# A change to a kernel

A Trainium2 kernel in Tile. Each change is traced through the code before it is run; then its result is given, and at the end why.

## The kernel

This version passes the check below.

~~~python
from contextlib import ExitStack
import concourse.bass as bass
import concourse.tile as tile
from concourse import mybir
from concourse.masks import make_identity
from concourse._compat import with_exitstack
F32 = mybir.dt.float32
BF16 = mybir.dt.bfloat16
FP8 = mybir.dt.float8e3
I32 = mybir.dt.int32
U32 = mybir.dt.uint32
AF = mybir.ActivationFunctionType
ALU = mybir.AluOpType
AX = mybir.AxisListType
P = 128
N_TOK, TOK_D = 32, 300
N_MH, EMB = 20, 64
ROW = EMB + 1
D1, D2, D3 = 1024, 512, 256
TOK_GROUP = 2
TOK_LAG = 3
TOK_BUFS = 8
WAKE = 16
BLOCK = 512
LAYER_TILES = 2
HALF = P // 2
N_SMALL = 3 * N_MH + 4
ONEHOT = 6
SPLIT = 7
PART = 3 * SPLIT
STEPS = -(-HALF // ONEHOT)
TABLE_PACE = 1.3
LAYER_TIME = 2.5
SMALL = ("o4", "e1", "e2", "e3", "o1", "o2", "o3")
WIDE_IN_FRONT = ("mh1", "mh3", "oh2")
G_COLS = 7 * ROW
IDX_MH = N_TOK
IDX_COLS = N_TOK + N_SMALL
@with_exitstack
def kernel_body(
    ctx: ExitStack,
    tc: tile.TileContext,
    idx: bass.AP,
    word: bass.AP,
    mh1: bass.AP,
    mh2: bass.AP,
    mh3: bass.AP,
    oh1: bass.AP,
    oh2: bass.AP,
    oh3: bass.AP,
    oh4: bass.AP,
    w1: bass.AP,
    b1: bass.AP,
    w2: bass.AP,
    b2: bass.AP,
    w3: bass.AP,
    b3: bass.AP,
    wd: bass.AP,
    bd: bass.AP,
    out: bass.AP,
):
    nc = tc.nc
    B = out.shape[0]
    NSUB, N = BLOCK // P, LAYER_TILES * P
    M1, M2, M3 = D1 // P, D2 // P, D3 // P
    tables = {"o4": oh4, "e1": mh1, "e2": mh2, "e3": mh3, "o1": oh1, "o2": oh2, "o3": oh3}
    slices, n_h = {}, 0
    for f in SMALL:
        n = -(-tables[f].shape[0] // P)
        slices[f] = (n_h, n_h + n)
        n_h += n
    tokp = ctx.enter_context(tc.tile_pool(name="tok", bufs=TOK_BUFS))
    const = ctx.enter_context(tc.tile_pool(name="const", bufs=1))
    idxp = ctx.enter_context(tc.tile_pool(name="idx", bufs=3))
    keyp = ctx.enter_context(tc.tile_pool(name="keys", bufs=1))
    scp = ctx.enter_context(tc.tile_pool(name="sc", bufs=2))
    ohp = ctx.enter_context(tc.tile_pool(name="onehot", bufs=2))
    cp = ctx.enter_context(tc.tile_pool(name="counts", bufs=2))
    gp = ctx.enter_context(tc.tile_pool(name="g", bufs=2))
    wp = ctx.enter_context(tc.tile_pool(name="wide", bufs=4))
    xsp = ctx.enter_context(tc.tile_pool(name="x_small", bufs=3))
    xtp = ctx.enter_context(tc.tile_pool(name="x_tok", bufs=2))
    hp = ctx.enter_context(tc.tile_pool(name="h", bufs=1))
    ps_h = ctx.enter_context(tc.tile_pool(name="ps_h", bufs=2, space=bass.MemoryType.PSUM))
    ps_c = ctx.enter_context(tc.tile_pool(name="ps_c", bufs=1, space=bass.MemoryType.PSUM))
    ps_g = ctx.enter_context(tc.tile_pool(name="ps_g", bufs=1, space=bass.MemoryType.PSUM))
    ps_v = ctx.enter_context(tc.tile_pool(name="ps_v", bufs=1, space=bass.MemoryType.PSUM))
    chunk_rows = [
        [(300, 428)],
        [(428, 556)],
        [(556, 684)],
        [(684, 748), (256, 300)],
        [(0, 128)],
        [(128, 256)],
    ]
    chunk_k = [sum(b - a for a, b in rows) for rows in chunk_rows]
    NK = len(chunk_rows)
    ident = const.tile([P, P], F32, name="ident")
    make_identity(nc, ident)
    ident_bf = const.tile([P, P], BF16, name="ident_bf")
    nc.vector.tensor_copy(ident_bf, ident)
    scale = const.tile([P, 3], F32, name="scale")
    nc.vector.memset(scale, 1.0)
    nc.vector.memset(scale[:, 0:1], 1.0 / N_MH)
    nc.vector.memset(scale[0:EMB, 1:2], 1.0 / N_MH)
    own = ps_v.tile([P, 512], F32, name="own")
    tok_sum = own[:, 128 : 128 + TOK_D]
    iota_i = keyp.tile([P, n_h], I32, name="iota_i", tag="low")
    nc.gpsimd.iota(iota_i, pattern=[[1, n_h]], base=0, channel_multiplier=0)
    iota_s = keyp.tile([P, n_h], BF16, name="iota_s", tag="keys")
    nc.vector.tensor_copy(iota_s, iota_i)
    nc.vector.tensor_copy(own[:, 0 : n_h // 2], iota_s.bitcast(F32))
    iota = own[:, 0 : n_h // 2].bitcast(BF16)
    first = const.tile([P, 2, N_SMALL], I32, name="first")
    lookups = [("e1", N_MH), ("e2", N_MH), ("e3", N_MH), ("o1", 1), ("o2", 1), ("o3", 1), ("o4", 1)]
    at = 0
    for f, n in lookups:
        nc.vector.memset(first[:, :, at : at + n], slices[f][0])
        at += n
    terms = const.tile([P, n_h, 3 * ROW], BF16, name="terms")
    twice = const.tile([P, P], F32, name="twice")
    nc.vector.tensor_single_scalar(twice, ident, 2.0, op=ALU.mult)
    minus = const.tile([P, P], BF16, name="minus")
    nc.vector.tensor_single_scalar(minus, ident, -1.0, op=ALU.mult)
    def load_tables(part0, tag):
        raw = hp.tile([P, PART, ROW], F32, name="raw", tag=tag)
        for f in SMALL:
            table, (h0, h1) = tables[f], slices[f]
            full, rest = divmod(table.shape[0], P)
            a, b = max(h0, part0), min(h0 + full, part0 + PART)
            if a < b:
                nc.sync.dma_start(
                    out=raw[:, a - part0 : b - part0, :],
                    in_=table[(a - h0) * P : (b - h0) * P, :].rearrange("(h p) d -> p h d", p=P),
                )
            if rest and part0 <= h0 + full < part0 + PART:
                nc.vector.memset(raw[:, h0 + full - part0, :], 0.0)
                nc.sync.dma_start(out=raw[0:rest, h0 + full - part0, :], in_=table[full * P :, :])
        return raw
    def convert_tables():
        tags = ("even", "odd")
        parts = range(0, n_h, PART)
        raws = [load_tables(parts[k], tags[k]) for k in range(2)]
        yield
        pieces = []
        for k, part0 in enumerate(parts):
            for at in range(part0, min(part0 + PART, n_h), SPLIT):
                pieces.append((k, at, min(at + SPLIT, part0 + PART, n_h)))
        def term(p, c):
            _, a, b = pieces[p]
            return terms[:, a:b, c * ROW : (c + 1) * ROW]
        def rows(p):
            k, a, b = pieces[p]
            return raws[k][:, a - parts[k] : b - parts[k], :]
        def make(p, c):
            if c == 0:
                nc.scalar.activation(term(p, 0), rows(p), AF.Copy, scale=2.0)
                return
            _, a, b = pieces[p]
            left = ps_h.tile([P, SPLIT, ROW], F32, name="left", tag="ph")[:, 0 : b - a, :]
            nc.tensor.matmul(left, twice, rows(p), start=True, stop=False)
            for k in range(c):
                nc.tensor.matmul(left, minus, term(p, k), start=False, stop=(k == c - 1))
            nc.scalar.activation(term(p, c), left, AF.Copy)
        for step in range(len(pieces) + 2):
            for c in (2, 1, 0):
                if 0 <= step - c < len(pieces):
                    make(step - c, c)
            k, _, b = pieces[min(max(step - 2, 0), len(pieces) - 1)]
            if step >= 2 and b in parts and k + 2 < len(parts):
                raws.append(load_tables(parts[k + 2], tags[k % 2]))
            yield 1
    w1_sb = const.tile([P, NK, D1], F32, name="w1_sb")
    w2_sb = const.tile([P, M1, D2], F32, name="w2_sb")
    w3_sb = const.tile([P, M2, D3], F32, name="w3_sb")
    wd_sb = const.tile([P, M3], F32, name="wd_sb")
    b1_sb = const.tile([P, M1], F32, name="b1_sb")
    b2_sb = const.tile([P, M2], F32, name="b2_sb")
    b3_sb = const.tile([P, M3], F32, name="b3_sb")
    bd_sb = const.tile([1, 1], F32, name="bd_sb")
    def load_weights():
        for k, rows in enumerate(chunk_rows):
            at = 0
            for a, b in rows:
                nc.sync.dma_start(out=w1_sb[at : at + b - a, k, :], in_=w1[a:b, :])
                at += b - a
        nc.sync.dma_start(out=w2_sb, in_=w2.rearrange("(k p) m -> p k m", p=P))
        nc.sync.dma_start(out=w3_sb, in_=w3.rearrange("(k p) m -> p k m", p=P))
        for sb, dram in ((wd_sb, wd), (b1_sb, b1), (b2_sb, b2), (b3_sb, b3), (bd_sb, bd)):
            nc.sync.dma_start(out=sb, in_=dram)
    n_groups = N_TOK // TOK_GROUP
    n_all = B // P * n_groups + TOK_LAG
    sums_of = {}
    token_indices = {}
    def add_up(t, q, rows):
        a, b = rows[:, 0:TOK_D], rows[:, TOK_D : 2 * TOK_D]
        if q == 0:
            nc.vector.tensor_add(tok_sum, a, b)
        else:
            nc.vector.tensor_add(tok_sum, tok_sum, a)
            to = tok_sum
            if q == n_groups - 1:
                to = sums_of[t] = gp.tile([P, TOK_D], F32, name="g_tok")
            nc.vector.tensor_add(to, tok_sum, b)
    def tokens():
        under_way = []
        for n in range(n_all):
            if n < n_all - TOK_LAG:
                t, q = divmod(n, n_groups)
                it = token_indices[t // NSUB][:, t % NSUB, :].bitcast(U32)
                rows = tokp.tile([P, TOK_GROUP * TOK_D], F32, name="tok_rows")
                for r in range(TOK_GROUP):
                    j = q * TOK_GROUP + r
                    nc.gpsimd.indirect_dma_start(
                        out=rows[:, r * TOK_D : (r + 1) * TOK_D],
                        out_offset=None,
                        in_=word,
                        in_offset=bass.IndirectOffsetOnAxis(ap=it[:, j : j + 1], axis=0),
                    )
                under_way.append((t, q, rows))
            if n >= TOK_LAG:
                add_up(*under_way.pop(0))
            yield 1
    def load_indices(blk):
        b0 = blk * BLOCK
        it = idxp.tile([P, NSUB, N_TOK], I32, name="it")
        nc.sync.dma_start(
            out=it, in_=idx[b0 : b0 + BLOCK, 0:N_TOK].rearrange("(s p) c -> p s c", p=P)
        )
        ix = keyp.tile([P, NSUB // 2, 2, N_SMALL], I32, name="ix")
        for s in range(NSUB):
            nc.sync.dma_start(
                out=ix[(s % 2) * HALF : (s % 2 + 1) * HALF, s // 2],
                in_=idx[b0 + s * P : b0 + (s + 1) * P, IDX_MH:IDX_COLS].rearrange(
                    "(f p) c -> p f c", p=HALF
                ),
            )
        token_indices[blk] = it
        return ix
    def lookup_keys(ix):
        pairs = NSUB // 2
        low = keyp.tile([P, pairs, 2, N_SMALL], I32, name="low", tag="low")
        nc.vector.tensor_single_scalar(low, ix, P - 1, op=ALU.bitwise_and)
        nc.vector.tensor_single_scalar(ix, ix, 7, op=ALU.logical_shift_right)
        keys = keyp.tile([P, pairs, 2, 2 * N_SMALL], BF16, name="keys", tag="keys")
        for r in range(pairs):
            view = keys[:, r].rearrange("p w (f c) -> p w f c", f=2)
            nc.vector.tensor_copy(view[:, 0], low[:, r])
            nc.vector.tensor_add(view[:, 1], ix[:, r], first)
        return keys
    def key_columns(keys):
        pairs = NSUB // 2
        pk = ps_h.tile([P, pairs, 2, P], BF16, name="pk", tag="ph")
        for r in range(pairs):
            for w in range(2):
                nc.tensor.transpose(pk[:, r, w, :], keys[:, r, w, :], ident_bf)
        sc = scp.tile([P, pairs, 2, 2, HALF, 2], BF16, name="sc")
        n = pairs * 2 * P
        nc.vector.tensor_copy(
            sc.rearrange("p r w t b d -> p (r w t b) d"),
            pk.rearrange("p r w b -> p (r w b)").unsqueeze(2).to_broadcast([P, n, 2]),
        )
        return sc
    def one_hots(sc, s, i):
        b = i * ONEHOT
        rows = min(ONEHOT, HALF - b)
        row1 = ohp.tile([P, ONEHOT, P], BF16, name="row1")
        slice1 = ohp.tile([P, ONEHOT, n_h], BF16, name="slice1")
        for w, (one, n) in enumerate(((row1, P), (slice1, n_h))):
            shape = [P, rows, n // 2, 2]
            nc.vector.tensor_tensor(
                one[:, 0:rows, :].rearrange("p i (n d) -> p i n d", d=2),
                iota[:, 0:n].rearrange("p (n d) -> p n d", d=2).unsqueeze(1).to_broadcast(shape),
                sc[:, s // 2, w, s % 2, b : b + rows, :].unsqueeze(2).to_broadcast(shape),
                ALU.is_equal,
            )
        return row1, slice1
    def counts(cnt, hot, i):
        b = i * ONEHOT
        rows = min(ONEHOT, HALF - b)
        n = rows // 2
        pc = ps_c.tile([P, 2, 2, 512], F32, name="pc")
        for k in range(rows):
            for f in range(2):
                half = slice(f * HALF, (f + 1) * HALF)
                at = k % n * n_h
                nc.tensor.matmul(
                    pc[:, f, k // n, at : at + n_h],
                    hot[0][half, k, :],
                    hot[1][half, k, :],
                    start=True,
                    stop=True,
                )
        nc.scalar.activation(
            cnt[:, :, b : b + rows, :].rearrange("l f (g k) h -> l f g (k h)", g=2),
            pc[:, :, :, 0 : n * n_h],
            AF.Copy,
            scale=0.5,
            saturate=False,
        )
    def small_sums(g, cnt):
        by_slice = cnt.rearrange("l f p h -> l (f p) h")
        for i in (0, 2, 4, 6):
            pair = SMALL[i : i + 2]
            pg = ps_g.tile([P, 2, 3 * ROW], F32, name="pg")
            for j, f in enumerate(pair):
                h0, h1 = slices[f]
                for h in range(h0, h1):
                    nc.tensor.matmul(
                        pg[:, j, :], by_slice[:, :, h], terms[:, h, :], start=(h == h0), stop=(h == h1 - 1)
                    )
                    yield 1
            at = i * ROW
            n = len(pair)
            nc.vector.tensor_reduce(
                g[:, at : at + n * ROW].rearrange("p (f d) -> p f d", f=n),
                pg[:, 0:n, :].rearrange("p f (c d) -> p f d c", c=3),
                AX.X,
                ALU.add,
            )
            yield None
    def wide_term(g):
        wide = wp.tile([P, 1], F32, name="wide")
        nc.vector.tensor_reduce(
            wide,
            g[:, EMB : EMB + 6 * ROW].rearrange("p (c d) -> p c d", d=2 * ROW)[:, :, 0:2],
            AX.XY,
            ALU.add,
        )
        nc.vector.tensor_add(g[:, EMB : EMB + 1], wide, g[:, G_COLS - 1 : G_COLS])
    class Block:
        def __init__(self, first, n):
            self.first, self.n, self.missing = first, n * P, 2 * n
            self.small = xsp.tile([P, 4, N], F32, name="x_small")
            self.wide = wp.tile([1, N], F32, name="wide_row")
            self.tok = None
        def columns(self, t):
            return slice((t - self.first) * P, (t - self.first + 1) * P)
        def add_small(self, t, g):
            at = self.columns(t)
            pt = ps_h.tile([P, 4, P], F32, name="pt", tag="ph")
            nc.tensor.transpose(pt[:, 3, :], g[:, 0:P], ident)
            for k in range(3):
                c = (1 + 2 * k) * ROW + 1
                nc.tensor.transpose(pt[:, k, :], g[:, c : c + P], ident)
            nc.vector.tensor_tensor(
                self.small[:, 0:3, at], pt[:, 0:3, :], scale.unsqueeze(2).to_broadcast([P, 3, P]), ALU.mult
            )
            nc.vector.tensor_copy(self.small[0:EMB, 3, at], pt[0:EMB, 3, :])
            nc.vector.tensor_copy(self.wide[:, at], pt[EMB : EMB + 1, 3, :])
        def add_tokens(self, t, g):
            if self.tok is None:
                self.tok = xtp.tile([P, 2, N], F32, name="x_tok")
            at = self.columns(t)
            rest = TOK_D - 2 * P
            pt = ps_h.tile([P, 3, P], F32, name="pt", tag="ph")
            for k in range(2):
                nc.tensor.transpose(pt[:, k, :], g[:, k * P : (k + 1) * P], ident)
            nc.tensor.transpose(pt[0 : EMB + rest, 2, :], g[:, TOK_D - rest - EMB : TOK_D], ident)
            nc.vector.tensor_single_scalar(self.tok[:, :, at], pt[:, 0:2, :], 1.0 / N_TOK, op=ALU.mult)
            nc.vector.tensor_single_scalar(
                self.small[EMB : EMB + rest, 3, at], pt[EMB : EMB + rest, 2, :], 1.0 / N_TOK, op=ALU.mult
            )
        def chunk(self, k):
            x = self.small[:, k, :] if k < 4 else self.tok[:, k - 4, :]
            return x[: chunk_k[k], 0 : self.n]
    def layer(dst, weights, bias, srcs, n_out):
        n = srcs[0].shape[-1]
        for m in range(n_out):
            ph = ps_h.tile([P, N], F32, name="ph", tag="ph")
            for k, src in enumerate(srcs):
                nc.tensor.matmul(
                    ph[:, 0:n],
                    weights[: src.shape[0], k, m * P : (m + 1) * P],
                    src,
                    start=(k == 0),
                    stop=(k == len(srcs) - 1),
                )
                if k < len(srcs) - 1:
                    yield 1
            nc.scalar.activation(dst[:, m, 0:n], ph[:, 0:n], AF.Relu, bias=bias[:, m : m + 1])
            yield 1
        yield None
    def mlp(block):
        n = block.n
        h1 = hp.tile([P, M1, N], F32, name="h1", tag="odd")
        yield from layer(h1, w1_sb, b1_sb, [block.chunk(k) for k in range(NK)], M1)
        h2 = hp.tile([P, M2, N], F32, name="h2", tag="even")
        yield from layer(h2, w2_sb, b2_sb, [h1[:, k, 0:n] for k in range(M1)], M2)
        h3 = hp.tile([P, M3 + 1, N], F32, name="h3", tag="odd")
        yield from layer(h3, w3_sb, b3_sb, [h2[:, k, 0:n] for k in range(M2)], M3)
        po = ps_h.tile([1, N], F32, name="po", tag="ph")
        for k in range(M3):
            nc.tensor.matmul(
                po[:, 0:n], wd_sb[:, k : k + 1], h3[:, k, 0:n], start=(k == 0), stop=(k == M3 - 1)
            )
        y = h3[0:1, M3, 0:n]
        nc.vector.tensor_add(y, po[:, 0:n], block.wide[:, 0:n])
        nc.scalar.activation(y, y, AF.Sigmoid, bias=bd_sb)
        b0 = block.first * P
        nc.sync.dma_start(out=out[b0 : b0 + n, :].rearrange("n o -> o n"), in_=y)
        yield M3
    class Paced:
        def __init__(self, gen, size=1):
            self.gen, self.size, self.done = gen, size, 0
        def to(self, size):
            begun = self.done
            while self.done < size:
                work = next(self.gen, self)
                if work is self or (work is None and self.done > begun):
                    return
                self.done += (work or 0) * self.size
        def finish(self):
            for _ in self.gen:
                pass
    def sums_by_step(gen):
        done, n_pairs = 0, 4
        n_first = slices["e1"][1] - slices["o4"][0]
        n_second = slices["e3"][1] - slices["e2"][0]
        for i in range(STEPS):
            steps = STEPS - (n_pairs - 1)
            upto = n_first + -(-n_second * i // steps)
            for work in gen:
                if work is None:
                    break
                done += work
                if n_first < done < n_first + n_second and done == upto:
                    break
            yield done
    tiles = B // P
    n_steps = tiles * STEPS + WAKE
    mlp_work = NK * M1 + M1 * M2 + M2 * M3 + M3
    sizes = [LAYER_TILES] * (tiles // LAYER_TILES - 1) + [1] * LAYER_TILES
    ends = [n for k, size in enumerate(sizes) for n in [sum(sizes[: k + 1])] * size]
    block_of, waiting = {}, []
    def ready(t):
        return max(-(-(n_groups * (t + 1) + TOK_LAG) * n_steps // n_all) + 1, (t + 2) * STEPS + 1)
    def transpose(add, t, g):
        if t not in block_of:
            n = ends[t] - t
            block = Block(t, n)
            block_of.update({t + k: block for k in range(n)})
        block = block_of[t]
        add(block, t, g)
        block.missing -= 1
        return None if block.missing else block
    ctx.enter_context(tc.manual_schedule())
    ix = load_indices(0)
    toks = Paced(tokens())
    tables_on_chip = convert_tables()
    next(tables_on_chip)
    tables_on_chip = Paced(tables_on_chip)
    sc = key_columns(lookup_keys(ix))
    hot = one_hots(sc, 0, 0)
    layers, before, g = None, None, None
    for step in range(n_steps):
        t, i = divmod(step, STEPS)
        s = t % NSUB
        if i == 0:
            if g is not None:
                wide_term(g)
                waiting.append((step + 1, Block.add_small, t - 2, g))
            sums = g = None
            if 1 <= t <= tiles:
                g = gp.tile([P, G_COLS], F32, name="g")
                sums = sums_by_step(small_sums(g, cnt))
            if t < tiles:
                if s == 0 and t:
                    sc = next_sc
                cnt = cp.tile([P, 2, HALF, n_h], FP8, name="cnt", tag="counts")
        if t < tiles:
            hot_now = hot
            if s == 1 and i == 0 and t + NSUB < tiles:
                ix = load_indices(t // NSUB + 1)
            if s == 2 and i == 0 and t + NSUB < tiles + 1:
                next_keys = lookup_keys(ix)
            if i < STEPS - 1:
                hot = one_hots(sc, s, i + 1)
            elif t + 1 < tiles:
                hot = one_hots(next_sc if s == NSUB - 1 else sc, (s + 1) % NSUB, 0)
            counts(cnt, hot_now, i)
            tables_on_chip.to(TABLE_PACE * (step - 2))
            if t == 1 and i == STEPS - 1:
                load_weights()
        if waiting and step >= waiting[0][0]:
            block = transpose(*waiting.pop(0)[1:])
            if block:
                if layers:
                    layers.finish()
                layers = Paced(mlp(block), LAYER_TIME * block.n / P)
                last = block.first + block.n // P
                begin, left = step, (ready(ends[last] - 1) if last < tiles else n_steps) - step
        known = set(sums_of)
        toks.to(n_all * (step + 1) / n_steps)
        for k in set(sums_of) - known:
            waiting.append((step + 2, Block.add_tokens, k, sums_of.pop(k)))
        if s == 2 and i == 1 and t + NSUB < tiles + 1:
            next_sc = key_columns(next_keys)
        ahead = 0
        if sums:
            done = next(sums)
            ahead = n_h * (i + 1) / STEPS - done
        if layers:
            layers.to(mlp_work * layers.size * (step + 1 - begin) / left + ahead)
    layers.finish()
    for _, *what in waiting:
        block = transpose(*what)
    Paced(mlp(block)).finish()
def kernel(**inputs):
    import numpy as np
    import concourse.bacc as bacc
    from concourse.bass_utils import run_bass_kernel_spmd
    a = {k: np.asarray(v) for k, v in inputs.items()}
    def w(name):
        return a["L0_rec_" + name]
    batch = a["r_token_idx"].shape[0]
    indices = [a["r_token_idx"], a["r_mh1_idx"], a["r_mh2_idx"], a["r_mh3_idx"]]
    indices += [a[f"r_oh{i}_idx"][:, None] for i in (1, 2, 3, 4)]
    laid = {"idx": np.concatenate(indices, axis=1), "word_emb": w("word_emb")}
    for t in ("mh1", "mh2", "mh3", "oh1", "oh2", "oh3", "oh4"):
        row = [w("emb_" + t), w("wide_" + t)]
        laid[t] = np.concatenate(row[::-1] if t in WIDE_IN_FRONT else row, axis=1)
    for i in (1, 2, 3):
        laid[f"W{i}"] = w(f"W{i}")
        laid[f"b{i}"] = w(f"b{i}").reshape(-1, P).T
    laid["Wd"] = w("Wd").reshape(-1, P).T
    laid["bd"] = w("bd").reshape(1, 1)
    nc = bacc.Bacc("TRN2", target_bir_lowering=False, num_devices=1)
    arrays, args = {}, []
    for name, x in laid.items():
        x = np.ascontiguousarray(x)
        arrays[f"in_{name}_dram"] = x
        args.append(
            nc.dram_tensor(
                f"in_{name}_dram", x.shape, mybir.dt.from_np(x.dtype), kind="ExternalInput"
            ).ap()
        )
    args.append(nc.dram_tensor("out_0_dram", (batch, 1), F32, kind="ExternalOutput").ap())
    with tile.TileContext(nc) as tc:
        kernel_body(tc, *args)
    r = run_bass_kernel_spmd(nc, [arrays], core_ids=[0])
    return r.results[0]["out_0_dram"]
~~~

## The check

Each version is built for the chip and then run in the instruction-level simulator with its race detector on. The run must end, and the outputs must be finite and agree with the reference within bounds. A version can fail by a data race, a semaphore race, a deadlock, NaN or inf, wrong values, a read of memory that it has not written, or a refusal by the build. The simulator fills memory that was never written with NaN and refuses most reads of bytes that still belong to an earlier tile. Tile gives a tile its slot at its first write; tiles of one tag take their slots in the order in which the code first writes them, while other ready work may be reordered; a deadlock over slots is found when the kernel is built. The race detector takes semaphore waits and drains, with what follows from them, as order. Queue order serves between TensorE's matmuls and transposes, except in the row-tile case below; on another engine it does not order a compute instruction's write after an earlier compute instruction's read, whatever the distance. It also counts as data races, when nothing orders them, two engines on one PSUM bank and 32-partition quadrant, reads included; two matmuls from different row tiles of one tiling mode into one bank and quadrant; and two Pool instructions in which different Q7 cores both read or both write the same 16 partitions, the cores being counted from each operand's start partition. A wait on an engine's compute instruction covers its earlier compute instructions. Most reads of SBUF or PSUM bytes last written under another tensor's name are refused, padding included.

## Change 1, to the kernel above

~~~diff
--- before.py
+++ after.py
@@ -19,10 +19,10 @@
 D1, D2, D3 = 1024, 512, 256
 TOK_GROUP = 2
 TOK_LAG = 3
-TOK_BUFS = 8
+TOK_BUFS = 6
 WAKE = 16
 BLOCK = 512
-LAYER_TILES = 2
+LAYER_TILES = 3
 HALF = P // 2
 N_SMALL = 3 * N_MH + 4
 ONEHOT = 6
@@ -77,8 +77,8 @@
     ohp = ctx.enter_context(tc.tile_pool(name="onehot", bufs=2))
     cp = ctx.enter_context(tc.tile_pool(name="counts", bufs=2))
     gp = ctx.enter_context(tc.tile_pool(name="g", bufs=2))
-    wp = ctx.enter_context(tc.tile_pool(name="wide", bufs=4))
-    xsp = ctx.enter_context(tc.tile_pool(name="x_small", bufs=3))
+    wp = ctx.enter_context(tc.tile_pool(name="wide", bufs=3))
+    xsp = ctx.enter_context(tc.tile_pool(name="x_small", bufs=2))
     xtp = ctx.enter_context(tc.tile_pool(name="x_tok", bufs=2))
     hp = ctx.enter_context(tc.tile_pool(name="h", bufs=1))
     ps_h = ctx.enter_context(tc.tile_pool(name="ps_h", bufs=2, space=bass.MemoryType.PSUM))
@@ -118,9 +118,9 @@
         nc.vector.memset(first[:, :, at : at + n], slices[f][0])
         at += n
     terms = const.tile([P, n_h, 3 * ROW], BF16, name="terms")
-    twice = const.tile([P, P], F32, name="twice")
+    twice = xtp.tile([P, P], F32, name="twice", tag="x_tok")
     nc.vector.tensor_single_scalar(twice, ident, 2.0, op=ALU.mult)
-    minus = const.tile([P, P], BF16, name="minus")
+    minus = xtp.tile([P, P], BF16, name="minus", tag="x_tok")
     nc.vector.tensor_single_scalar(minus, ident, -1.0, op=ALU.mult)
     def load_tables(part0, tag):
         raw = hp.tile([P, PART, ROW], F32, name="raw", tag=tag)
@@ -350,7 +350,7 @@
             nc.vector.tensor_copy(self.wide[:, at], pt[EMB : EMB + 1, 3, :])
         def add_tokens(self, t, g):
             if self.tok is None:
-                self.tok = xtp.tile([P, 2, N], F32, name="x_tok")
+                self.tok = xtp.tile([P, 2, N], F32, name="x_tok", tag="x_tok")
             at = self.columns(t)
             rest = TOK_D - 2 * P
             pt = ps_h.tile([P, 3, P], F32, name="pt", tag="ph")
@@ -430,7 +430,8 @@
     tiles = B // P
     n_steps = tiles * STEPS + WAKE
     mlp_work = NK * M1 + M1 * M2 + M2 * M3 + M3
-    sizes = [LAYER_TILES] * (tiles // LAYER_TILES - 1) + [1] * LAYER_TILES
+    sizes = [LAYER_TILES] * (tiles // LAYER_TILES - 1) + [2, 1, 1, 1]
+    assert sum(sizes) == tiles
     ends = [n for k, size in enumerate(sizes) for n in [sum(sizes[: k + 1])] * size]
     block_of, waiting = {}, []
     def ready(t):
~~~

### Trace

1. Hunks in order:
   - TOK_BUFS goes from 8 to 6 (pool `tok`), and LAYER_TILES from 2 to 3, so `N` is 384. That touches x_small, wide_row, x_tok, h1, h2, h3, ph and po.
   - `wide` bufs goes from 4 to 3, and `x_small` bufs from 3 to 2.
   - `twice` and `minus` move from `const` into pool `xtp`, tag "x_tok", bufs=2.
   - Block.tok gets the explicit tag "x_tok", which was already its default.
   - `sizes` ends with [2, 1, 1, 1], and an assert is added.

2. PSUM shapes. `ph` [P, 384] F32 is 1536 bytes and `po` the same, each in one 2 KiB bank. `pt` and `pk` are unchanged. The banks are 2 for ps_h, 4 for `pc`, 1 for `pg` (1560 bytes) and 1 for `own`, which makes 8. A matmul of 384 columns is under 512. This closes.

3. SBUF growth per partition:
   - tok: 6 x 2400 against 8 x 2400, -4800.
   - x_small: 2 x 6144 against 3 x 4096, 0.
   - wide_row: 3 x 1536 against 4 x 1024, +512 (the [P,1] tag drops by 32).
   - x_tok: 2 x 3072 against 2 x 2048, +2048.
   - const: -512 - 256 = -768.
   - "odd": h1 is 12288 against 8192, +4096.
   - "even": h2 is 6144, where `raw` at 21*65*4 = 5460, padded to 5472, was the maximum, +672.

   The net is about +1.7 KiB. The total depends on `n_h`: terms is 390*n_h, cnt 256*n_h and slice1 24*n_h. `n_h` comes from table sizes that are not printed, so the total cannot be formed.

4. Sizes. The sum is 3*(tiles//3 - 1) + 5, which equals `tiles` only when tiles mod 3 is 2. With 32 tiles, 3*9 + 5 = 32 holds; 128 holds too. The batch is not printed, so the assert stays open. The tail [2,1,1,1] looks fitted to one such count. For 32 tiles, `ends` reads 3,3,3,6,..., 27, 29,29,30,31,32. Block takes n = ends[t] - t only at the first tile of a block, so n is 3, then 2, then 1.

5. Is `twice` or `minus` still wanted when the first Block.tok is written? The tag now carries three first writes in order: `twice`, `minus`, then Block 0's x_tok. With bufs=2, the third needs a slot released by one of the first two. Each release depends on every accessor of that tile. The readers are in `make`: `nc.tensor.matmul(left, twice, rows(p), start=True, stop=False)` and `nc.tensor.matmul(left, minus, term(p, k), ...)`, for c = 1 and 2 of every piece.

6. How many pieces are there? `iota` has n_h bf16 elements and `one_hots` slices `iota[:, 0:n]` with n = P, reshaped and broadcast to 128 values. So n_h is at least 128. Parts of 21 split by 7 then give 18 pieces for the first 126 slices and at least one more, 19 or more. The generator makes len(pieces) + 2 trips, at least 21, and the last trips still make c = 2 or c = 1 terms. With 19 pieces, trip index 20 makes (18, c=2), which reads `twice` and `minus`.

7. When does the first `add_tokens` come? With 32 tiles, n_all = 32*16 + 3 = 515 and n_steps = 32*11 + 16 = 368. `add_up` of tile 0, q = 15, runs at n = 18, so Paced must have a size above 18. 515*(step+1)/368 is 16.79 at step 11 and 18.19 at step 12. Hence sums_of[0] appears in step 12, and `waiting.append((step + 2, Block.add_tokens, ...))` gives step 14. The list is otherwise empty, so `transpose` runs it in step 14.

8. Where is the table conversion then? In step 14 `tables_on_chip.to(TABLE_PACE * (step - 2))` is called with 15.6, so 16 trips (0 to 15) are traced. At least 5 remain. Step 15 goes to 16.9 (17 trips), step 16 to 18.2 (19), step 17 to 19.5 (20) and step 18 to 20.8 (21). So matmuls reading `twice` and `minus` are traced in steps 15 to 18 at least, after the first write of x_tok in step 14.

9. Does another batch change that? With 8 tiles the ratio is 131/104 = 1.26, so the sum comes in step 14 and add_tokens in step 16, with 19 trips traced of 21 or more. With 128 tiles it is again step 14. The overlap holds for these counts.

10. Is it a wait that closes, or a cycle? In `add_tokens`, PE transposes into `pt` (tag "ph"), then `nc.vector.tensor_single_scalar(self.tok[:, :, at], pt[:, 0:2, :], ...)` is x_tok's first write. It waits for the release of `twice` or `minus`, and so for the PE matmuls of trips 16 to 20. In step 15, `one_hots(sc, s, i + 1)` follows on VectorE. In step 16, `counts` on PE reads that one-hot, and the trips of step 16 follow those matmuls on PE. The Trainium skill gives VectorE a strict FIFO queue and says TensorE matmuls start in program order. Kept in written order, the chain is: x_tok write -> release -> trip 17/18 matmul -> counts of step 16 -> one_hots of step 15 -> x_tok write. That is a cycle.

11. Could reordering open it? The table matmuls do not depend on x_tok by data. Their `left` tiles need "ph" slots, of which `pt` holds one and the other keeps turning over. A free scheduler could pull them forward. But `ctx.enter_context(tc.manual_schedule())` stands before all of this, and the whole loop is paced by hand, which points to the written order being kept. The body of that call is not printed, so this is the remaining doubt.

12. Before the change, both tiles sat in `const` with a slot each and were never released against anything. The tag "x_tok" then held only Block tiles.

13. Other pools. `tok` with 6: TOK_LAG 3 keeps at most 4 rows tiles alive, since the append precedes the pop. x_small with 2: block k+2 needs the first layer of block k's mlp finished. `layers.finish()` traces all of block k before block k+1's mlp starts. At the tail, token sums of a later tile can be transposed ahead of the small sums of the one before, so three blocks may be open. With 32 tiles, tokens of tile 31 are complete near step 365 and small sums of tile 29 are queued at step 341. By then tile 29's block has both parts, so no third block is incomplete, though its mlp may still be under way. This is a secondary slot risk.

14. Weighing. The first fault met is the third tile of tag "x_tok", wanted in step 14 while both slots belong to constants read until step 18 or later. In written order no slot can be freed, and the build should report the slot deadlock. The SBUF total and the assert remain open but look tuned. The forecast is a deadlock.

Verdict before the run: it deadlocks (chance of passing: 10 in 100).

### Result

The version deadlocked.

~~~text
DeadlockException: Deadlock detected!
Tile tok_rows_985 (needed by I-988, InstDMACopy from kernel.py::214) is waiting for a slot of tag 'tok_rows' (without tag= or offset=, a tile's tag is its name) of pool 'tok' (bufs=6); all of that tag's slots are held by tok_rows_717, tok_rows_783, tok_rows_791, tok_rows_852, tok_rows_914, tok_rows_923.
Tile x_tok_845 (needed by I-850, InstTensorScalarPtr from kernel.py::360) is waiting for a slot of tag 'x_tok' (without tag= or offset=, a tile's tag is its name) of pool 'x_tok' (bufs=2); all of that tag's slots are held by minus_131, twice_129.
If the tiles on a line above must be live at the same time, raise bufs= for their tag or give some of them another tag.
  line 540, in kernel: with tile.TileContext(nc) as tc:
~~~

## Trying a fix

Step 10 found this: x_tok_845 waits at I-850 while twice_129 and minus_131 hold both slots. The tok_rows_985 line follows from it, since the `add_up` calls sit behind that VectorE write. Tag "wide_row" first serves a Block in step 23 and has three slots.

~~~diff
--- before.py
+++ after.py
@@ -119,7 +119,7 @@
         at += n
     terms = const.tile([P, n_h, 3 * ROW], BF16, name="terms")
-    twice = xtp.tile([P, P], F32, name="twice", tag="x_tok")
+    twice = wp.tile([P, P], F32, name="twice", tag="wide_row")
     nc.vector.tensor_single_scalar(twice, ident, 2.0, op=ALU.mult)
-    minus = xtp.tile([P, P], BF16, name="minus", tag="x_tok")
+    minus = wp.tile([P, P], BF16, name="minus", tag="wide_row")
     nc.vector.tensor_single_scalar(minus, ident, -1.0, op=ALU.mult)
     def load_tables(part0, tag):
~~~

Block 0's x_tok then finds both its slots free. Its wide_row takes the third slot of that tag, and Block 1's comes near step 56, after the table matmuls. The constants need 512 and 256 bytes in 1536-byte slots, so no space is added. With 32 tiles, x_small's two slots also suffice at the tail. The unprinted n_h leaves the SBUF total open, and the batch leaves the assert open; passing is likely. Chance of passing: 84 in 100.

The patched version passed the check.

The pass confirms that "wide_row" has room for both constants, and that the SBUF total and the assert hold; the patched version was not run on a chip. The patch cures the fault for the check. It keeps every size of the change, at the price of making the wide row of Block 1, and perhaps that of Block 2, wait for the last readers of a constant. The pass does not prove the step numbers in the forecast.

## Why change 1 failed

The build's slot rule, given in the check, decides the case: a tile takes its slot at its first write, and a tag has only `bufs` slots. A tile that finds them all taken waits for every accessor of an earlier one. Before the change `twice` and `minus` stood in `const`, each with a slot that no other tile wanted. The full chain of waits through both engines remains likely, since the message names only slots.

On a chip. The build stops while the instructions are being ordered, so no program exists and nothing reaches a chip.

On a chip. The build stops while the instructions are being ordered, so no program exists and nothing reaches a chip.

The trace in hindsight. The forecast was right. Steps 7, 8 and 10 decided it. One statement in step 13 is false: "token sums of a later tile can be transposed ahead of the small sums of the one before" fails for 32 tiles, where small sums of tile 30 are due at step 353, while tokens of tile 31 come after the loop. The secondary slot risk rested on that; the patched version keeps the changed pool sizes and passes.

Steps 4, 7 and 9 assumed batch sizes that are not printed, and step 11 assumed the effect of `manual_schedule`. The patched version adds no byte to the failing one by the printed shapes, so its pass also settles the space doubt of step 3 and the open assert of step 4.

To carry over. When constants move into a rotating tag under a hand-paced schedule, compare their last traced reader with the first write of the tile that needs their slot, and check whether that reader sits behind the waiting engine.
